# A change to a kernel

A Trainium2 kernel in raw Bass. Each change is traced through the code before it is run; then its result is given, and at the end why.

## The inputs

From the reference program:

~~~python
kernel_name = 'mk_conv_seq_d2_conv_nchw512_25f242'
~~~

The reference program's inputs, by name, type and shape:

~~~text
x: float32 [8, 512, 32, 32]
L0_conv_gamma: float32 [512]
L0_conv_beta: float32 [512]
L0_conv_w_qkv: float32 [1536, 512]
L0_conv_b_qkv: float32 [1536]
L0_conv_w_proj: float32 [512, 512]
L0_conv_b_proj: float32 [512]
L1_conv_gn_gamma: float32 [512]
L1_conv_gn_beta: float32 [512]
L1_conv_q_w: float32 [512, 512]
L1_conv_q_b: float32 [512]
L1_conv_k_w: float32 [512, 512]
L1_conv_k_b: float32 [512]
L1_conv_v_w: float32 [512, 512]
L1_conv_v_b: float32 [512]
L1_conv_proj_w: float32 [512, 512]
L1_conv_proj_b: float32 [512]
~~~

## The kernel

This version passes the check below. Parts that the changes do not touch are left out, as marked.

~~~python
from contextlib import ExitStack
import concourse.bass as bass
from concourse import mybir
ALU = mybir.AluOpType
ACT = mybir.ActivationFunctionType
AX = mybir.AxisListType
F32 = mybir.dt.float32
F32R = mybir.dt.float32r
P = 128
B, C, N = 8, 512, 1024
HEADS, GROUPS = 8, 32
HD = C // HEADS
KT = C // P
MT = N // P
HALF = 512
NH = N // HALF
PAIRS = HEADS // 2
BLK = 2 * MT
GRP = HALF // P
SCALE0 = float(HD) ** -0.5
SCALE1 = float(C) ** -0.5
EPS0, EPS1 = 1e-5, 1e-6
LOWEST = -3.4028234e38
S_PRE = 2 + MT // 2
S_PAIR = BLK + 2 + KT
S_POST = S_PRE + (PAIRS - 1) * S_PAIR + BLK + KT
S_BATCH = S_POST + KT + MT // 2 + MT
T_PAIR = 2 * BLK
T_POST = PAIRS * T_PAIR
T_BATCH = T_POST + 2 + 2 * MT
O_GN1 = 4 * PAIRS
O_GN0 = O_GN1 + 2
O_PV1 = O_GN0 + 2
O_BATCH = O_PV1 + NH * KT
M_BATCH = PAIRS * BLK + MT
R_BATCH = 4 * PAIRS + NH
G_BATCH = 4 * PAIRS
E_PRE, E_PAIR = 4, 6
E_K1 = E_PRE + (PAIRS - 1) * E_PAIR + 2
E_V1 = E_K1 + KT
E_BATCH = E_V1 + MT // 2
GN_STEPS = NH * KT + 4
assert S_BATCH % 2 == 0 and S_PAIR % 2 == 0 and S_POST % 2 == 0 and T_BATCH % 2 == 0 and O_BATCH % 2 == 0
def attention_blocks(nc, x, wq0, wk0, wv0, wp0, wq1, wk1, wv1, wp1, vectors, ident, gmean, out):
    with ExitStack() as ctx:
        def sb(name, shape, dt=F32):
            return ctx.enter_context(nc.sbuf_tensor(name, shape, dt))
        def sem(name):
            return ctx.enter_context(nc.semaphore(name))
        def dram(name, shape):
            return nc.dram_tensor(name, shape, F32, kind="Internal").ap()
        WQK_D = dram("wqk_split", [PAIRS + 1, P, 2 * KT * 2 * P])
        WV_D = dram("wv_split", [P, 2 * KT * C])
        WP_D = dram("wp_split", [PAIRS, P, 2 * C])
        M1_D = dram("m1_split", [P, 2 * KT * C])
        M2_D = dram("m2_split", [P, 2 * KT * C])
        R_D = dram("inverse_sums", [2, GRP, P])
        base = (nc.sbuf_base + 31) // 32 * 32
        sb("arena", [P, 5 * KT * N])
        def at(name, shape, k, dt=F32):
            return nc.alloc_sbuf_tensor_at(name, shape, dt, offset=base + 4 * k)
# ... lines 62 to 66 left out
        xn = at("xn", [P, 2, KT, N], 3 * KT * N, F32R)
        w_raw = at("w_raw", [P, 4, KT, C], 3 * KT * N)
        y = sb("y", [P, KT, N])
        kq = sb("kq", [P, 8, N], F32R)
# ... lines 71 to 73 left out
        wqk = sb("wqk", [P, 2, KT, 2 * P], F32R)
        wp = sb("wp", [P, 2, C], F32R)
# ... lines 76 to 97 left out
        sps = [ctx.enter_context(nc.psum_tensor(f"sps{i}", [P, N], F32)) for i in range(2)]
        tps = [ctx.enter_context(nc.psum_tensor(f"tps{i}", [P, HALF], F32)) for i in range(2)]
        ops = [ctx.enter_context(nc.psum_tensor(f"ops{i}", [P, HALF], F32)) for i in range(2)]
        BQ0, BK0, BV0, BP0, G0, BE0, BQ1, BK1, BV1, BP1, G1, BE1 = range(12)
        KB1, TWC, BO0, BO1 = range(4)
        ptv = pt[:].rearrange("p (l m n) -> p l m n", l=2, m=MT)
        wbig = [pt[:, i * 2 * KT * C:(i + 1) * 2 * KT * C].rearrange("p (l k n) -> p l k n", l=2, k=KT)
                for i in range(2)]
# ... lines 106 to 111 left out
        LOW, HIGH = slice(0, HD), slice(HD, P)
        own = (LOW, HIGH)
        other = (HIGH, LOW)
        s_ready = [sem("s_ready0"), sem("s_ready1")]
        s_free = [sem("s_free0"), sem("s_free1")]
# ... lines 117 to 119 left out
        o_ready = [sem("o_ready0"), sem("o_ready1")]
        o_done = sem("o_done")
# ... lines 122 to 132 left out
        ev_hi = sem("ev_hi")
        first_head = sem("first_head")
        k_dup = sem("k_dup")
# ... lines 136 to 142 left out
        gn_lo = sem("gn_lo")
# ... lines 144 to 146 left out
        wp_in = sem("wp_in")
# ... lines 148 to 159 left out
        p_one = sem("p_one")
        def s_unit(b, u):
            return u % 2, b * (S_BATCH // 2) + u // 2
        def s_pair(b, p, j):
            return j % 2, b * (S_BATCH // 2) + p * (S_PAIR // 2) + (S_PRE + j) // 2
        def o_unit(b, u):
            return u % 2, b * (O_BATCH // 2) + 1 + u // 2
        def o_count(b, u):
            return b * O_BATCH + 2 + u + 1 + 2
        block = ctx.enter_context(nc.Block())
        def halves(t):
            return [t[:, :, h * C:(h + 1) * C] for h in range(2)]
        def split_place(t):
            return t.rearrange("p (l k n) -> p l k n", l=2, k=KT)
# ... lines 174 to 182 left out
        QK_OUT, W_OUT = 2 * 16 * (PAIRS + 1), 16 * (PAIRS + 2)
        @block.sync
        def _(sp):
            def load(dst, w, n):
                sp.dma_start(dst, w.rearrange("(k p) n -> p k n", p=P)).then_inc(w_in[n], 16)
# ... lines 188 to 208 left out
            def store_whole(n, dst, sem):
                sp.dma_start(dst, split[n].bitcast(F32).rearrange("p l k n -> p (l k n)")).then_inc(sem, 16)
# ... lines 211 to 224 left out
            def spread_inverse(c, slot):
                sp.wait_ge(rb_free, c + 1)
                sp.wait_ge(inv_done, c + 1)
                sp.dma_start(R_D[slot].rearrange("g p -> p g"), rinv[:, slot, :],
                             allow_slow_non_contiguous=True).then_inc(r_mid, 16)
                sp.wait_ge(r_mid, 16 * (c + 1))
                src = R_D[slot].rearrange("g p -> (g p)").rearrange("(a n) -> a n", a=1)
                sp.dma_start(rb[:, slot, :], src.broadcast_to([P, HALF])).then_inc(r_in, 16)
            def after_qk(k_unit, q_unit, weights):
                sp.wait_ge(s_free[k_unit[0]], k_unit[1] + 2)
                for t in range(2, 6):
                    a, z = own[t % 2], other[t % 2]
                    sp.dma_start(kq[z, t, :].bitcast(F32), kq[a, t, :].bitcast(F32)).then_inc(k_dup, 16)
                sp.wait_ge(s_ready[q_unit[0]], q_unit[1] + 1)
                sp.dma_start(wqkf, weights).then_inc(wqk_in, 16)
            with sp.Fori(0, B) as b:
# ... lines 241 to 244 left out
                with sp.Fori(0, PAIRS - 1) as p:
                    for g in range(4):
                        spread_inverse(b * R_BATCH + p * 4 + g, g % 2)
                    after_qk(s_pair(b, p, BLK), s_pair(b, p, BLK + 3), WQK_D[p + 2])
                    proj = s_pair(b, p, BLK + 1 + KT)
                    sp.wait_ge(s_ready[proj[0]], proj[1] + 1)
                    sp.dma_start(wpf, WP_D[p + 1]).then_inc(wp_in, 16)
                for g in range(4):
                    spread_inverse(b * R_BATCH + 4 * (PAIRS - 1) + g, g % 2)
                pv = o_unit(b, O_GN1 - 2)
                sp.wait_ge(o_ready[pv[0]], pv[1] + 1)
                sp.dma_start(pt[:, 0:2 * KT * C].bitcast(F32), M1_D).then_inc(m_in, 16)
                sp.dma_start(pt[:, 2 * KT * C:].bitcast(F32), M2_D).then_inc(m_in, 16)
                pv = o_unit(b, O_GN1 - 1)
                sp.wait_ge(y_set, b * KT + KT)
                sp.wait_ge(o_ready[pv[0]], pv[1] + 1)
                sp.dma_start(xin[:], x[bass.ds(following, 1)].rearrange("b p k n -> (b p) k n")).then_inc(x_in, 16)
                proj = s_unit(b, S_POST - 1)
                sp.wait_ge(s_ready[proj[0]], proj[1] + 1)
                sp.dma_start(wpf, WP_D[0]).then_inc(wp_in, 16)
                for h in range(NH):
                    spread_inverse(b * R_BATCH + 4 * PAIRS + h, h)
                    for c in range(KT):
                        if h == NH - 1 and c == KT - 1:
                            bank, n = o_unit(b, O_BATCH - 1)
                            sp.wait_ge(o_ready[bank], n + 1)
                            sp.dma_start(wvf, WV_D).then_inc(wv_in, 16)
                        sp.wait_ge(o_done, o_count(b, O_PV1 + h * KT + c))
                        cols = slice(h * HALF, (h + 1) * HALF)
                        sp.dma_start(out[b, :, c, cols], y[:, c, cols]).then_inc(y_out, 16)
# ... lines 275 to 280 left out
        def _(pe):
            mm = nc.tensor.matmul
            def by_vector(dst, w, col):
                for c in range(KT):
                    for k in range(KT):
                        ins = mm(dst[:, c:c + 1], w[:, k, c * P:(c + 1) * P], vec[:, col, k:k + 1],
                                 start=k == 0, stop=k == KT - 1)
                return ins
            def product(left, right):
                for c in range(KT):
                    for k in range(KT):
                        ins = mm(sps[c // 2][:, c % 2 * HALF:(c % 2 + 1) * HALF],
                                 left[:, k, c * P:(c + 1) * P], right[:, k, :], start=k == 0, stop=k == KT - 1)
                    ins.then_inc(p_mm, 1)
            def s_take(unit):
                pe.wait_ge(s_free[unit[0]], unit[1] + 1)
                return sps[unit[0]]
            def split_mm(dst, left, right):
                n = len(left)
                for k in range(n):
                    for i, (a, w) in enumerate(((0, 0), (0, 1), (1, 0))):
                        ins = mm(dst, left[k][a], right[k][w], start=k == 0 and i == 0,
                                 stop=k == n - 1 and i == 2)
                return ins
            def cut(t, lo, hi):
                return [[t[:, l, k, lo:hi] for l in range(2)] for k in range(KT)]
            def gn_matmul(b, which, u, i):
                bank, n = o_unit(b, u + i)
                pe.wait_ge(o_done, o_count(b, u + i) - 2)
                pe.wait_ge(gn_stat, b * (2 * (KT + 1)) + which * (KT + 1) + KT + i)
                src = mv[:, :, 0] if i == 0 else gs[:, 1, :]
                mm(ops[bank][:, 0:KT], gm[:], src, start=True, stop=True).then_inc(o_ready[bank], 1)
            def two_halves(units, left, right, arrival=None):
                dsts = [s_take(unit) for unit in units]
                for k in range(KT):
                    if arrival is not None:
                        pe.wait_ge(gn_lo, arrival + k + 1)
                    for n, (unit, dst) in enumerate(zip(units, dsts)):
                        for h in range(2):
                            for i, (a, w) in enumerate(((0, 0), (0, 1), (1, 0))):
                                last = mm(dst[:, h * HALF:(h + 1) * HALF], left(n, h, k, a), right(h, k, w),
                                          start=k == 0 and i == 0, stop=k == KT - 1 and i == 2)
                        if k == KT - 1:
                            last.then_inc(s_ready[unit[0]], 1)
            def v_units(b, first, w):
                for m in range(0, MT, 2):
                    two_halves([s_unit(b, first + m // 2)], lambda n, h, k, a: xn[:, a, k, (m + h) * P:(m + h + 1) * P],
                               lambda h, k, l: w[:, l, k, :])
            def channel_units(units, w, los, arrival=None):
                two_halves(units, lambda n, h, k, a: w[:, a, k, los[n]:los[n] + P],
                           lambda h, k, l: xn[:, l, k, h * HALF:(h + 1) * HALF], arrival)
            def scores0(unit, i):
                head, m = i // MT, i % MT
                dst = s_take(unit)
                for h in range(NH):
                    for l in range(2):
                        last = mm(dst[:, h * HALF:(h + 1) * HALF], kq[:, head, m * P:(m + 1) * P],
                                  kq[:, 2 + 2 * l + head, h * HALF:(h + 1) * HALF], start=l == 0, stop=l == 1)
                last.then_inc(s_ready[unit[0]], 1)
            def transposes(t, unit, i):
                pe.wait_ge(s_free[unit[0]], unit[1] + 2)
                for h in range(2):
                    pe.wait_ge(t_done, t + h + 1)
                    for j in range(4):
                        last = nc.tensor.transpose(tps[h][:, j * P:(j + 1) * P],
                                                   pr[:, i % 2, (4 * h + j) * P:(4 * h + j + 1) * P], idn[:])
                    last.then_inc(t_ready[h], 1)
            def pv0(b, p, g, tiles, blocks=range(GRP)):
                lo, hi = blocks[0] * P, blocks[-1] * P + P
                if tiles[0] == 0:
                    if g % 2 == 0:
                        pe.wait_ge(vp_done, b * HEADS + p * 2 + (g // 2 + 1))
                    pe.wait_ge(o_done, b * O_BATCH + p * 4 + (2 + g + 1))
                    pe.wait_ge(t_done, b * T_BATCH + p * T_PAIR + (2 * (GRP * g + blocks[-1] + 1) + 2))
                head = g // 2
                for m in tiles:
                    for l in range(2):
                        last = mm(ops[g % 2][:, lo:hi], vp[:, m, head * P:(head + 1) * P],
                                  pts[g % 2][l][:, m, lo:hi],
                                  start=m == 0 and l == 0, stop=m == MT - 1 and l == 1)
                if tiles[-1] == MT - 1 and blocks[-1] == GRP - 1:
                    last.then_inc(o_ready[g % 2], 1)
            def projection(b, p, h, units):
                pe.wait_ge(o_split, b * G_BATCH + p * 4 + (h + 3 + 1))
                for j, unit in enumerate(units):
                    dst = s_take(unit)
                    for c in range(2):
                        t = 2 * j + c
                        last = split_mm(dst[:, c * HALF:(c + 1) * HALF],
                                        [[wp[:, l, t * P:(t + 1) * P] for l in range(2)]],
                                        [[kq[:, 6 + l, h * HALF:(h + 1) * HALF] for l in range(2)]])
                    last.then_inc(s_ready[unit[0]], 1)
            def pair(b, p, unit_of, more):
                pe.wait_ge(k_dup, b * (64 * PAIRS) + p * 64 + 64)
                scores0(unit_of(0), 0)
                scores0(unit_of(1), 1)
                for i in range(BLK):
                    if i + 2 < BLK:
                        scores0(unit_of(i + 2), i + 2)
                    transposes(b * T_BATCH + p * T_PAIR + 2 * i, unit_of(i), i)
                    if i >= GRP:
                        shares = (0, 3, 6, 8, 8) if i >= BLK - GRP else (0, 2, 4, 6, 8)
                        if shares[i % GRP] < shares[i % GRP + 1]:
                            pv0(b, p, i // GRP - 1, range(shares[i % GRP], shares[i % GRP + 1]))
                if more:
                    pe.wait_ge(wqk_in, b * (16 * PAIRS) + p * 16 + 48)
                    channel_units([unit_of(BLK)], wqk, (P,))
                    pe.wait_ge(wp_in, b * (16 * PAIRS) + p * 16 + 16)
                    projection(b, p, 0, (unit_of(BLK + 1), unit_of(BLK + 2)))
                    pv0(b, p, 3, range(MT))
                    channel_units([unit_of(BLK + 3)], wqk, (0,))
                    projection(b, p, 1, (unit_of(BLK + 4), unit_of(BLK + 5)))
                else:
                    pv0(b, p, 3, range(MT), range(GRP // 2))
                    pv0(b, p, 3, range(MT), range(GRP // 2, GRP))
                    pe.wait_ge(wp_in, b * (16 * PAIRS) + p * 16 + 16)
                    projection(b, p, 0, (unit_of(BLK), unit_of(BLK + 1)))
                    projection(b, p, 1, (unit_of(BLK + 2), unit_of(BLK + 3)))
            pe.wait_ge(w_in[M1], 32)
            product(wk1_raw, wq1_raw)
            pe.wait_ge(c_in, 16 * 3)
# ... lines 402 to 417 left out
            with pe.Fori(0, B) as b:
                pe.wait_ge(p_vec, 7 + 2 * KT)
                pe.wait_ge(wqk_in, b * (16 * PAIRS) + 32)
                channel_units([s_unit(b, 0), s_unit(b, 1)], wqk, (P, 0), b * (2 * KT))
                pe.wait_ge(wv_in, b * 16 + 16)
                v_units(b, 2, wbig[0])
                with pe.Fori(0, PAIRS - 1) as p:
                    pair(b, p, lambda j: s_pair(b, p, j), True)
                pair(b, PAIRS - 1, lambda j: s_unit(b, S_PRE + (PAIRS - 1) * S_PAIR + j), False)
                gn_matmul(b, 1, O_GN1, 0)
                gn_matmul(b, 1, O_GN1, 1)
                pe.wait_ge(m_in, b * 32 + 32)
                for c in range(0, KT, 2):
                    channel_units([s_unit(b, S_POST + c), s_unit(b, S_POST + c + 1)], wbig[0],
                                  (c * P, c * P + P), b * (2 * KT) + KT if c == 0 else None)
                for h in range(NH):
                    pe.wait_ge(t_done, b * T_BATCH + (T_POST + h + 1))
                    split_mm(tps[h][:], cut(tw, 0, P), cut(xn, h * HALF, (h + 1) * HALF)).then_inc(t_ready[h], 1)
                v_units(b, S_POST + KT, wbig[1])
                def scores1(i):
                    unit = s_unit(b, S_POST + KT + MT // 2 + i)
                    dst = s_take(unit)
                    for h in range(NH):
                        last = split_mm(dst[:, h * HALF:(h + 1) * HALF], cut(xn, i * P, (i + 1) * P),
                                        [[kq[:, l * KT + k, h * HALF:(h + 1) * HALF] for l in range(2)]
                                         for k in range(KT)])
                    last.then_inc(s_ready[unit[0]], 1)
# ... lines 445 to 474 left out
        def _(act):
            def hi_of(dst, src, bias, sem, scale=1.0):
                nc.scalar.activation(dst, src, ACT.Identity, bias=bias, scale=scale).then_inc(sem, 1)
            def group_norm(b, src, which):
                act.wait_ge(gn_coef, b * 2 + (which + 1))
                for k in range(KT):
                    hi_of(xn[:, 0, k, :], src[:, k, :], gs[:, 3, k:k + 1], gn_hi, gs[:, 6, k:k + 1])
            def filled(unit):
                act.wait_ge(s_ready[unit[0]], unit[1] + 1)
                return sps[unit[0]]
            def exp(i, m, unit, free):
                act.wait_ge(maxed, m + 1)
                if free is not None:
                    act.wait_ge(t_ready[1], free)
                nc.scalar.activation(pr[:, i % 2, :], sps[unit[0]][:], ACT.Exp, bias=nmax[:, i % 4:i % 4 + 1],
                                     accum_out=rsum[:, i // GRP % 2, i % GRP:i % GRP + 1]).then_inc(s_free[unit[0]], 1)
            def p_hi(t, i, buf):
                for h in range(2):
                    act.wait_ge(t_ready[h], t + 1)
                    dst = pts[buf][0][:, 4 * h:4 * h + 4, i % GRP * P:(i % GRP + 1) * P]
                    nc.scalar.activation(dst, tps[h][:].rearrange("p (m n) -> p m n", m=4),
                                         ACT.Identity, bias=0.0).then_inc(hi_done, 1)
            def move(b, p, g):
                e = g // 2
                act.wait_ge(o_ready[g % 2], b * (O_BATCH // 2) + p * 2 + (1 + g // 2 + 1))
                act.wait_ge(o_done, b * O_BATCH + p * 4 + (2 + g + 2))
                nc.scalar.activation(otmp[own[e], :], ops[g % 2][other[e], :], ACT.Identity,
                                     bias=0.0).then_inc(o_moved, 1)
            def v_hi(p, e):
                src = v32x[:, :, p, e] if isinstance(p, int) else v32[:, :, bass.ds(p * 2 * HD + e * HD, HD)]
                nc.scalar.activation(vpx[:, :, 3 * e, :], src, ACT.Identity, bias=0.0).then_inc(ev_hi, 1)
            def qk_hi(unit, slot, col, p):
                src = filled(unit)
                for e in range(2):
                    bias = vec[own[e], col, p:p + 1] if isinstance(p, int) else vec[own[e], col, bass.ds(p, 1)]
                    hi_of(kq[own[e], slot + e, :], src[own[e], :], bias, ev_hi)
            def pair(b, p, unit_of, more):
                tn = b * (T_BATCH // 2) + p * BLK
                m = b * M_BATCH + p * BLK
                exp(0, m, unit_of(0), None)
                exp(1, m + 1, unit_of(1), None)
                for i in range(BLK):
                    g = i // GRP
                    if i % GRP == 0:
                        act.wait_ge(o_ready[g % 2], b * (O_BATCH // 2) + p * 2 + (1 + g // 2))
                    if i == GRP:
                        act.wait_ge(y_set, b * KT + KT)
                    if i == BLK - 1:
                        move(b, p, 2)
                    p_hi(tn + i, i, g % 2)
                    if i + 2 < BLK:
                        exp(i + 2, m + i + 2, unit_of(i + 2), tn + i + 1)
                    if i >= 2 * GRP and i % GRP == 0:
                        move(b, p, g - 2)
                    if i in (0, GRP):
                        v_hi(p, i // GRP)
                if more:
                    qk_hi(unit_of(BLK), 2, BK0, p + 1)
                move(b, p, 3)
                act.wait_ge(rb_free, b * R_BATCH + p * 4 + (3 + 3))
                cols = slice(HALF, 2 * HALF)
                nc.scalar.activation(kq[own[1], 6, cols], osum[own[1], :], ACT.Identity, bias=0.0).then_inc(o3_hi, 1)
                if more:
                    qk_hi(unit_of(BLK + 3), 0, BQ0, p + 1)
            def merged_hi(n, done, k):
                act.wait_ge(p_mm, done + k + 1)
                nc.scalar.activation(split[n][:, 0, k, :], sps[k // 2][:, k % 2 * HALF:(k % 2 + 1) * HALF],
                                     ACT.Identity, bias=0.0, scale=scales.get(n, 1.0)).then_inc(w_hi[n], 1)
            for k in range(KT):
                if k == 0:
                    act.wait_ge(c_in, 16 * 3)
                merged_hi(M1, 0, k)
            act.wait_ge(x_in, 16)
# ... lines 548 to 596 left out
        def _(dve):
# ... lines 598 to 606 left out
            def lo_part(n, k, src, sem, by=1):
                dve.wait_ge(w_hi[n], k + 1)
                op.scalar_tensor_tensor(out=split[n][:, 1, k, :], in0=src, scalar=scales.get(n, 1.0),
                                        in1=split[n][:, 0, k, :].bitcast(F32), op0=ALU.mult,
                                        op1=ALU.subtract).then_inc(sem, by)
            def split_weight(n):
                dve.wait_ge(w_in[n], 16)
                for k in range(KT):
                    op.tensor_scalar(split[n][:, 0, k, :], raw[n][:, k, :], scales.get(n, 1.0), None,
                                     ALU.mult).then_inc(w_hi[n], 1)
                    if n == WV0:
                        lo_part(n, k, raw[n][:, k, :], wv_in, 16 // KT)
                    else:
                        lo_part(n, k, raw[n][:, k, :], w_lo[n])
            def split_merged(n, ks):
                for k in ks:
                    lo_part(n, k, sps[k // 2][:, k % 2 * HALF:(k % 2 + 1) * HALF],
                            s_free[k // 2] if n == M2 and k % 2 == 1 else w_lo[n])
# ... lines 625 to 637 left out
            def filled(unit):
                dve.wait_ge(s_ready[unit[0]], unit[1] + 1)
                return sps[unit[0]]
            def gn_stats(src, k, h):
                op.bn_stats(bst[:, k, h, :], src[:, k, h * HALF:(h + 1) * HALF]).then_inc(gn_step, 1)
            def gn_mean(b, which):
                dve.wait_ge(gn_step, b * (2 * GN_STEPS) + (which * GN_STEPS + NH * KT))
                op.memset(spare[:, 6:7], 0.0)
                for k in range(KT):
                    op.bn_aggr(mv[:, k, :], bst[:, k, :, :].rearrange("p h s -> p (h s)")).then_inc(gn_stat, 1)
# ... lines 648 to 658 left out
            def gn_variance(b, u, eps):
                bank, n = o_unit(b, u + 1)
                dve.wait_ge(o_ready[bank], n + 1)
                op.tensor_scalar(gs[:, 5, :], ops[bank][:, 0:KT], eps, None, ALU.add).then_inc(o_done, 1)
            def gn_coefficients(b, which, u, gamma, beta):
                step0 = b * (2 * GN_STEPS) + (which * GN_STEPS + NH * KT)
                dve.wait_ge(gn_pow, b * 2 + (which + 1))
                op.tensor_tensor(gs[:, 6, :], gs[:, 7, :], vec[:, gamma, :], ALU.mult).then_inc(gn_step, 1)
                dve.wait_ge(o_done, o_count(b, u))
                dve.wait_ge(gn_step, step0 + 3)
                op.tensor_tensor(gs[:, 4, :], gs[:, 2, :], gs[:, 6, :], ALU.mult).then_inc(gn_step, 1)
                dve.wait_ge(gn_step, step0 + 4)
                op.tensor_tensor(gs[:, 3, :], vec[:, beta, :], gs[:, 4, :], ALU.subtract).then_inc(gn_coef, 1)
                dve.wait_ge(gn_coef, b * 2 + (which + 1))
            def gn_apply(b, which, src, k):
                done = b * (2 * KT) + (which * KT + k)
                if k >= 2:
                    dve.wait_ge(gn_lo, done - 1)
                op.tensor_scalar(pr[:, k % 2, :], src[:, k, :], gs[:, 6, k:k + 1], gs[:, 3, k:k + 1],
                                 ALU.mult, ALU.add).then_inc(gn_val, 1)
                dve.wait_ge(gn_val, done + 1)
                dve.wait_ge(gn_hi, done + 1)
                op.tensor_tensor(xn[:, 1, k, :], pr[:, k % 2, :], xn[:, 0, k, :].bitcast(F32),
                                 ALU.subtract).then_inc(gn_lo, 1)
            def lo_of(dst, src, bias, hi, sem):
                op.scalar_tensor_tensor(out=dst, in0=src, scalar=bias, in1=hi.bitcast(F32), op0=ALU.add,
                                        op1=ALU.subtract).then_inc(sem, 1)
            def vec_of(col, e, p):
                return vec[own[e], col, p:p + 1] if isinstance(p, int) else vec[own[e], col, bass.ds(p, 1)]
            def k_lo(unit, e0, p):
                src = filled(unit)
                for e in range(2):
                    dve.wait_ge(ev_hi, e0 + e + 1)
                    lo_of(kq[own[e], 4 + e, :], src[own[e], :], vec_of(BK0, e, p), kq[own[e], 2 + e, :],
                          s_free[unit[0]] if e else first_head)
            def q_lo(unit, e0, p):
                src = filled(unit)
                for e in range(2):
                    dve.wait_ge(ev_hi, e0 + e + 1)
                    lo_of(kq[other[e], e, :], src[own[e], :], vec_of(BQ0, e, p), kq[own[e], e, :],
                          s_free[unit[0]] if e else first_head)
            def v_lo(e0, p, e):
                src = v32x[:, :, p, e] if isinstance(p, int) else v32[:, :, bass.ds(p * 2 * HD + e * HD, HD)]
                dve.wait_ge(ev_hi, e0 + 1)
                op.tensor_tensor(vpx[:, :, 1 + e, :], src, vpx[:, :, 3 * e, :].bitcast(F32),
                                 ALU.subtract).then_inc(vp_done, 1)
            def row_max(unit, m, i):
                src = filled(unit)
                op.tensor_reduce(out=nmax[:, i % 4:i % 4 + 1], in_=src[:], axis=AX.X, op=ALU.max,
                                 negate=True).then_inc(maxed, 1)
            def p_lo_part(m, i, buf):
                for h in range(2):
                    dve.wait_ge(hi_done, m * 2 + h + 1)
                    cols = slice(i % GRP * P, (i % GRP + 1) * P)
                    hi, lo = (t[:, 4 * h:4 * h + 4, cols] for t in pts[buf])
                    op.tensor_tensor(lo, tps[h][:].rearrange("p (m n) -> p m n", m=4), hi.bitcast(F32),
                                     ALU.subtract).then_inc(t_done, 1)
            def inverse(unit, i, sent=None):
                if sent is not None:
                    dve.wait_ge(r_mid, sent)
                dve.wait_ge(s_free[unit[0]], unit[1] + 2)
                slot = i // GRP % 2
                op.reciprocal(rinv[:, slot, :], rsum[:, slot, :]).then_inc(inv_done, 1)
            def joined(b, p, g):
                e = g // 2
                c = b * G_BATCH + p * 4 + g
                dve.wait_ge(o_moved, c + 1)
                dve.wait_ge(o_split, c + 1)
                op.tensor_tensor(osum[own[e], :], ops[g % 2][own[e], :], otmp[own[e], :], ALU.add).then_inc(o_done, 1)
            def add_projection(h, j, unit):
                cols = slice(h * HALF, (h + 1) * HALF)
                src = filled(unit)
                two = y[:, 2 * j:2 * j + 2, cols]
                op.tensor_tensor(two, src[:].rearrange("p (c n) -> p c n", c=2), two, ALU.add).then_inc(s_free[unit[0]], 1)
            def added_stats(h, j, unit):
                dve.wait_ge(s_free[unit[0]], unit[1] + 2)
                for c in range(2):
                    gn_stats(y, 2 * j + c, h)
            def pair(b, p, unit_of, more):
                m = b * M_BATCH + p * BLK
                row_max(unit_of(0), m, 0)
                row_max(unit_of(1), m + 1, 1)
                for i in range(BLK):
                    if i + 2 < BLK:
                        row_max(unit_of(i + 2), m + i + 2, i + 2)
                    if i > 2 * GRP and i % GRP == 1:
                        joined(b, p, i // GRP - 2)
                    if i == BLK - 1:
                        joined(b, p, 2)
                    if i in (1, GRP + 1):
                        v_lo(b * E_BATCH + p * E_PAIR + (E_PRE + i // GRP), p, i // GRP)
                    if i % GRP == GRP - 1:
                        g = i // GRP
                        inverse(unit_of(i), i, b * (16 * R_BATCH) + p * 64 + 16 * (g - 1) if g >= 2 else None)
                    p_lo_part(m + i, i, i // GRP % 2)
                dve.wait_ge(y_set, b * KT + KT)
                e0 = b * E_BATCH + p * E_PAIR + (E_PRE + 2)
                if more:
                    k_lo(unit_of(BLK), e0, p + 1)
                    add_projection(0, 0, unit_of(BLK + 1))
                    add_projection(0, 1, unit_of(BLK + 2))
                joined(b, p, 3)
                w, cols = own[1], slice(HALF, 2 * HALF)
                dve.wait_ge(o_done, b * O_BATCH + p * 4 + (2 + 3 + 3))
                dve.wait_ge(r_in, b * (16 * R_BATCH) + p * 64 + 64)
                op.tensor_tensor(osum[w, :], osum[w, :], rb[w, 1, :], ALU.mult).then_inc(rb_free, 1)
                if not more:
                    add_projection(0, 0, unit_of(BLK))
                dve.wait_ge(rb_free, b * R_BATCH + p * 4 + (3 + 3))
                dve.wait_ge(o3_hi, b * PAIRS + p + 1)
                op.tensor_tensor(kq[w, 7, cols], osum[w, :], kq[w, 6, cols].bitcast(F32), ALU.subtract).then_inc(o_split, 1)
                if more:
                    q_lo(unit_of(BLK + 3), e0 + 2, p + 1)
                    add_projection(1, 0, unit_of(BLK + 4))
                    add_projection(1, 1, unit_of(BLK + 5))
                else:
                    add_projection(0, 1, unit_of(BLK + 1))
                    added_stats(0, 0, unit_of(BLK))
                    add_projection(1, 0, unit_of(BLK + 2))
                    add_projection(1, 1, unit_of(BLK + 3))
                    added_stats(0, 1, unit_of(BLK + 1))
                    added_stats(1, 0, unit_of(BLK + 2))
                    added_stats(1, 1, unit_of(BLK + 3))
            dve.wait_ge(x_in, 16)
            for k in range(KT):
                for h in range(NH):
# ... lines 785 to 805 left out
            dve.wait_ge(p_mm, 2 * KT + 3)
            op.tensor_tensor(der[:, BO1, :], tps[0][:, 0:KT], vec[:, BP1, :], ALU.add).then_inc(p_vec, 1)
            with dve.Fori(0, B) as b:
                k_lo(s_unit(b, 0), b * E_BATCH, 0)
                q_lo(s_unit(b, 1), b * E_BATCH + 2, 0)
                with dve.Fori(0, PAIRS - 1) as p:
                    pair(b, p, lambda j: s_pair(b, p, j), True)
                pair(b, PAIRS - 1, lambda j: s_unit(b, S_PRE + (PAIRS - 1) * S_PAIR + j), False)
                gn_mean(b, 1)
# ... lines 815 to 835 left out
                def row_max1(i):
                    unit = s_unit(b, S_POST + KT + MT // 2 + i)
                    src = filled(unit)
                    op.memset(spare[:, 7:8], 0.0)
                    op.tensor_tensor_reduce(out=src[:], in0=src[:], in1=trow[:], scale=1.0, scalar=LOWEST,
                                            op0=ALU.add, op1=ALU.max,
                                            accum_out=rmax[:, i % 4:i % 4 + 1]).then_inc(raw_max, 1)
                    dve.wait_ge(raw_max, b * MT + i + 1)
                    op.tensor_scalar(nmax[:, i % 4:i % 4 + 1], rmax[:, i % 4:i % 4 + 1], -1.0, None,
                                     ALU.mult).then_inc(maxed, 1)
# ... lines 846 to 892 left out
        def _(pool):
            op = nc.gpsimd
            def group_norm(b, u):
                pool.wait_ge(o_done, o_count(b, u + 1))
                op.tensor_tensor(gs[:, 7, :], gs[:, 5, :], expo[:], ALU.pow).then_inc(gn_pow, 1)
            def pair(b, p):
                for g in range(3):
                    c = b * (3 * PAIRS) + p * 3 + g
                    w = own[g // 2]
                    cols = slice(g % 2 * HALF, (g % 2 + 1) * HALF)
                    pool.wait_ge(o_done, b * O_BATCH + p * 4 + (2 + g + 3))
                    pool.wait_ge(r_in, b * (16 * R_BATCH) + p * 64 + 16 * (g + 1))
                    op.tensor_tensor(kq[w, 6, cols], osum[w, :], rb[w, g % 2, :], ALU.mult).then_inc(o_hi, 1)
                    pool.wait_ge(o_hi, c + 1)
                    op.tensor_tensor(osum[w, :], osum[w, :], rb[w, g % 2, :], ALU.mult).then_inc(rb_free, 1)
                    pool.wait_ge(rb_free, b * R_BATCH + p * 4 + (g + 3))
                    op.tensor_tensor(kq[w, 7, cols], osum[w, :], kq[w, 6, cols].bitcast(F32),
                                     ALU.subtract).then_inc(o_split, 1)
            pool.wait_ge(p_one, 2)
            for n, s in enumerate((o_split, rb_free, rb_free)):
                op.memset(pspare[:, n:n + 1], 0.0).then_inc(s, 1)
# ... lines 914 to 920 left out
def kernel(**inputs):
# ... lines 922 to 925 left out
    def arr(name):
        return _np.asarray(inputs[name])
    def column(a):
        return _np.ascontiguousarray(a.reshape(-1, P).T)
# ... lines 930 to 942 left out
    for name, a in given.items():
        a = _np.ascontiguousarray(a)
        arrays[f"in_{name}"] = a
        args[name] = nc.dram_tensor(f"in_{name}", a.shape, _mybir.dt.from_np(a.dtype), kind="ExternalInput").ap()
    args["out"] = nc.dram_tensor("out_x", (B, P, KT, N), _mybir.dt.float32, kind="ExternalOutput").ap()
# ... lines 948 to 952 left out
~~~

## The check

Each version is built for the chip and then run in the instruction-level simulator with its race detector on. The run must end, and the outputs must be finite and agree with the reference within bounds. A version can fail by a data race, a semaphore race, a deadlock, NaN or inf, wrong values, a read of memory that it has not written, or a refusal by the build. The simulator fills memory that was never written with NaN and refuses most reads of bytes that still belong to an earlier tile.

## Change 1, to the kernel above

~~~diff
--- before.py
+++ after.py
@@ -22,13 +22,14 @@
 EPS0, EPS1 = 1e-5, 1e-6
 LOWEST = -3.4028234e38
 S_PRE = 2 + MT // 2
-S_PAIR = BLK + 2 + KT
-S_POST = S_PRE + (PAIRS - 1) * S_PAIR + BLK + KT
+S_PAIR = BLK + 2
+S_POST = S_PRE + (PAIRS - 1) * S_PAIR + BLK
 S_BATCH = S_POST + KT + MT // 2 + MT
 T_PAIR = 2 * BLK
 T_POST = PAIRS * T_PAIR
 T_BATCH = T_POST + 2 + 2 * MT
-O_GN1 = 4 * PAIRS
+O_PAIR = 4 + NH * KT
+O_GN1 = O_PAIR * PAIRS
 O_GN0 = O_GN1 + 2
 O_PV1 = O_GN0 + 2
 O_BATCH = O_PV1 + NH * KT
@@ -164,6 +165,10 @@
             return j % 2, b * (S_BATCH // 2) + p * (S_PAIR // 2) + (S_PRE + j) // 2
         def o_unit(b, u):
             return u % 2, b * (O_BATCH // 2) + 1 + u // 2
+        def o_pair(b, p, u):
+            return u % 2, b * (O_BATCH // 2) + p * (O_PAIR // 2) + (1 + u // 2)
+        def o_pair_count(b, p, u):
+            return b * O_BATCH + p * O_PAIR + (2 + u + 1 + 2)
         def o_count(b, u):
             return b * O_BATCH + 2 + u + 1 + 2
         block = ctx.enter_context(nc.Block())
@@ -245,22 +250,22 @@
                 with sp.Fori(0, PAIRS - 1) as p:
                     for g in range(4):
                         spread_inverse(b * R_BATCH + p * 4 + g, g % 2)
-                    after_qk(s_pair(b, p, BLK), s_pair(b, p, BLK + 3), WQK_D[p + 2])
-                    proj = s_pair(b, p, BLK + 1 + KT)
-                    sp.wait_ge(s_ready[proj[0]], proj[1] + 1)
+                    after_qk(s_pair(b, p, BLK), s_pair(b, p, BLK + 1), WQK_D[p + 2])
+                    proj = o_pair(b, p, O_PAIR - 1)
+                    sp.wait_ge(o_ready[proj[0]], proj[1] + 1)
                     sp.dma_start(wpf, WP_D[p + 1]).then_inc(wp_in, 16)
                 for g in range(4):
                     spread_inverse(b * R_BATCH + 4 * (PAIRS - 1) + g, g % 2)
-                pv = o_unit(b, O_GN1 - 2)
+                pv = o_unit(b, (PAIRS - 1) * O_PAIR + 2)
                 sp.wait_ge(o_ready[pv[0]], pv[1] + 1)
                 sp.dma_start(pt[:, 0:2 * KT * C].bitcast(F32), M1_D).then_inc(m_in, 16)
                 sp.dma_start(pt[:, 2 * KT * C:].bitcast(F32), M2_D).then_inc(m_in, 16)
-                pv = o_unit(b, O_GN1 - 1)
+                pv = o_unit(b, (PAIRS - 1) * O_PAIR + 3)
                 sp.wait_ge(y_set, b * KT + KT)
                 sp.wait_ge(o_ready[pv[0]], pv[1] + 1)
                 sp.dma_start(xin[:], x[bass.ds(following, 1)].rearrange("b p k n -> (b p) k n")).then_inc(x_in, 16)
-                proj = s_unit(b, S_POST - 1)
-                sp.wait_ge(s_ready[proj[0]], proj[1] + 1)
+                proj = o_unit(b, O_GN1 - 1)
+                sp.wait_ge(o_ready[proj[0]], proj[1] + 1)
                 sp.dma_start(wpf, WP_D[0]).then_inc(wp_in, 16)
                 for h in range(NH):
                     spread_inverse(b * R_BATCH + 4 * PAIRS + h, h)
@@ -310,25 +315,27 @@
                 pe.wait_ge(gn_stat, b * (2 * (KT + 1)) + which * (KT + 1) + KT + i)
                 src = mv[:, :, 0] if i == 0 else gs[:, 1, :]
                 mm(ops[bank][:, 0:KT], gm[:], src, start=True, stop=True).then_inc(o_ready[bank], 1)
-            def two_halves(units, left, right, arrival=None):
+            def two_halves(units, left, right, order):
                 dsts = [s_take(unit) for unit in units]
-                for k in range(KT):
+                for n, k, arrival in order:
                     if arrival is not None:
-                        pe.wait_ge(gn_lo, arrival + k + 1)
-                    for n, (unit, dst) in enumerate(zip(units, dsts)):
-                        for h in range(2):
-                            for i, (a, w) in enumerate(((0, 0), (0, 1), (1, 0))):
-                                last = mm(dst[:, h * HALF:(h + 1) * HALF], left(n, h, k, a), right(h, k, w),
-                                          start=k == 0 and i == 0, stop=k == KT - 1 and i == 2)
-                        if k == KT - 1:
-                            last.then_inc(s_ready[unit[0]], 1)
+                        pe.wait_ge(gn_lo, arrival)
+                    for h in range(2):
+                        for i, (a, w) in enumerate(((0, 0), (0, 1), (1, 0))):
+                            last = mm(dsts[n][:, h * HALF:(h + 1) * HALF], left(n, h, k, a), right(h, k, w),
+                                      start=k == 0 and i == 0, stop=k == KT - 1 and i == 2)
+                    if k == KT - 1:
+                        last.then_inc(s_ready[units[n][0]], 1)
             def v_units(b, first, w):
                 for m in range(0, MT, 2):
                     two_halves([s_unit(b, first + m // 2)], lambda n, h, k, a: xn[:, a, k, (m + h) * P:(m + h + 1) * P],
-                               lambda h, k, l: w[:, l, k, :])
-            def channel_units(units, w, los, arrival=None):
+                               lambda h, k, l: w[:, l, k, :], [(0, k, None) for k in range(KT)])
+            def channel_units(units, w, los, order):
                 two_halves(units, lambda n, h, k, a: w[:, a, k, los[n]:los[n] + P],
-                           lambda h, k, l: xn[:, l, k, h * HALF:(h + 1) * HALF], arrival)
+                           lambda h, k, l: xn[:, l, k, h * HALF:(h + 1) * HALF], order)
+            def channel_unit(unit, w, lo, arrival=None):
+                channel_units([unit], w, (lo,), [(0, k, None if arrival is None else arrival + k + 1)
+                                                 for k in range(KT)])
             def scores0(unit, i):
                 head, m = i // MT, i % MT
                 dst = s_take(unit)
@@ -350,7 +357,7 @@
                 if tiles[0] == 0:
                     if g % 2 == 0:
                         pe.wait_ge(vp_done, b * HEADS + p * 2 + (g // 2 + 1))
-                    pe.wait_ge(o_done, b * O_BATCH + p * 4 + (2 + g + 1))
+                    pe.wait_ge(o_done, b * O_BATCH + p * O_PAIR + (2 + g + 1))
                     pe.wait_ge(t_done, b * T_BATCH + p * T_PAIR + (2 * (GRP * g + blocks[-1] + 1) + 2))
                 head = g // 2
                 for m in tiles:
@@ -360,20 +367,14 @@
                                   start=m == 0 and l == 0, stop=m == MT - 1 and l == 1)
                 if tiles[-1] == MT - 1 and blocks[-1] == GRP - 1:
                     last.then_inc(o_ready[g % 2], 1)
-            def projection(b, p, h, units):
+            def projection(b, p, h):
                 pe.wait_ge(o_split, b * G_BATCH + p * 4 + (h + 3 + 1))
-                for j, unit in enumerate(units):
-                    dst = s_take(unit)
-                    for c in range(2):
-                        t = 2 * j + c
-                        last = split_mm(dst[:, c * HALF:(c + 1) * HALF],
-                                        [[wp[:, l, t * P:(t + 1) * P] for l in range(2)]],
-                                        [[kq[:, 6 + l, h * HALF:(h + 1) * HALF] for l in range(2)]])
-                    last.then_inc(s_ready[unit[0]], 1)
+                for c in range(KT):
+                    u = 4 + h * KT + c
+                    pe.wait_ge(o_done, o_pair_count(b, p, u) - 2)
+                    split_mm(ops[u % 2][:], [[wp[:, l, c * P:(c + 1) * P] for l in range(2)]],
+                             [[kq[:, 6 + l, h * HALF:(h + 1) * HALF] for l in range(2)]]).then_inc(o_ready[u % 2], 1)
             def pair(b, p, unit_of, more):
-                pe.wait_ge(k_dup, b * (64 * PAIRS) + p * 64 + 64)
-                scores0(unit_of(0), 0)
-                scores0(unit_of(1), 1)
                 for i in range(BLK):
                     if i + 2 < BLK:
                         scores0(unit_of(i + 2), i + 2)
@@ -384,18 +385,18 @@
                             pv0(b, p, i // GRP - 1, range(shares[i % GRP], shares[i % GRP + 1]))
                 if more:
                     pe.wait_ge(wqk_in, b * (16 * PAIRS) + p * 16 + 48)
-                    channel_units([unit_of(BLK)], wqk, (P,))
-                    pe.wait_ge(wp_in, b * (16 * PAIRS) + p * 16 + 16)
-                    projection(b, p, 0, (unit_of(BLK + 1), unit_of(BLK + 2)))
+                    channel_unit(unit_of(BLK), wqk, P)
+                    channel_unit(unit_of(BLK + 1), wqk, 0)
                     pv0(b, p, 3, range(MT))
-                    channel_units([unit_of(BLK + 3)], wqk, (0,))
-                    projection(b, p, 1, (unit_of(BLK + 4), unit_of(BLK + 5)))
+                    pe.wait_ge(k_dup, b * (64 * PAIRS) + p * 64 + 128)
+                    scores0(unit_of(BLK + 2), 0)
+                    scores0(unit_of(BLK + 3), 1)
                 else:
                     pv0(b, p, 3, range(MT), range(GRP // 2))
                     pv0(b, p, 3, range(MT), range(GRP // 2, GRP))
-                    pe.wait_ge(wp_in, b * (16 * PAIRS) + p * 16 + 16)
-                    projection(b, p, 0, (unit_of(BLK), unit_of(BLK + 1)))
-                    projection(b, p, 1, (unit_of(BLK + 2), unit_of(BLK + 3)))
+                pe.wait_ge(wp_in, b * (16 * PAIRS) + p * 16 + 16)
+                projection(b, p, 0)
+                projection(b, p, 1)
             pe.wait_ge(w_in[M1], 32)
             product(wk1_raw, wq1_raw)
             pe.wait_ge(c_in, 16 * 3)
@@ -418,18 +419,25 @@
             with pe.Fori(0, B) as b:
                 pe.wait_ge(p_vec, 7 + 2 * KT)
                 pe.wait_ge(wqk_in, b * (16 * PAIRS) + 32)
-                channel_units([s_unit(b, 0), s_unit(b, 1)], wqk, (P, 0), b * (2 * KT))
+                channel_unit(s_unit(b, 0), wqk, P, b * (2 * KT))
+                channel_unit(s_unit(b, 1), wqk, 0)
                 pe.wait_ge(wv_in, b * 16 + 16)
                 v_units(b, 2, wbig[0])
+                pe.wait_ge(k_dup, b * (64 * PAIRS) + 64)
+                scores0(s_unit(b, S_PRE), 0)
+                scores0(s_unit(b, S_PRE + 1), 1)
                 with pe.Fori(0, PAIRS - 1) as p:
                     pair(b, p, lambda j: s_pair(b, p, j), True)
                 pair(b, PAIRS - 1, lambda j: s_unit(b, S_PRE + (PAIRS - 1) * S_PAIR + j), False)
                 gn_matmul(b, 1, O_GN1, 0)
                 gn_matmul(b, 1, O_GN1, 1)
                 pe.wait_ge(m_in, b * 32 + 32)
-                for c in range(0, KT, 2):
-                    channel_units([s_unit(b, S_POST + c), s_unit(b, S_POST + c + 1)], wbig[0],
-                                  (c * P, c * P + P), b * (2 * KT) + KT if c == 0 else None)
+                arrival = b * (2 * KT) + KT
+                channel_units([s_unit(b, S_POST), s_unit(b, S_POST + 1)], wbig[0], (0, P),
+                              [(0, 0, arrival + 1), (1, 0, None), (0, 1, arrival + 2), (1, 1, None),
+                               (0, 2, arrival + 3), (0, 3, arrival + 4), (1, 2, None), (1, 3, None)])
+                for c in range(2, KT):
+                    channel_unit(s_unit(b, S_POST + c), wbig[0], c * P)
                 for h in range(NH):
                     pe.wait_ge(t_done, b * T_BATCH + (T_POST + h + 1))
                     split_mm(tps[h][:], cut(tw, 0, P), cut(xn, h * HALF, (h + 1) * HALF)).then_inc(t_ready[h], 1)
@@ -496,8 +504,8 @@
                                          ACT.Identity, bias=0.0).then_inc(hi_done, 1)
             def move(b, p, g):
                 e = g // 2
-                act.wait_ge(o_ready[g % 2], b * (O_BATCH // 2) + p * 2 + (1 + g // 2 + 1))
-                act.wait_ge(o_done, b * O_BATCH + p * 4 + (2 + g + 2))
+                act.wait_ge(o_ready[g % 2], b * (O_BATCH // 2) + p * (O_PAIR // 2) + (1 + g // 2 + 1))
+                act.wait_ge(o_done, b * O_BATCH + p * O_PAIR + (2 + g + 2))
                 nc.scalar.activation(otmp[own[e], :], ops[g % 2][other[e], :], ACT.Identity,
                                      bias=0.0).then_inc(o_moved, 1)
             def v_hi(p, e):
@@ -516,7 +524,7 @@
                 for i in range(BLK):
                     g = i // GRP
                     if i % GRP == 0:
-                        act.wait_ge(o_ready[g % 2], b * (O_BATCH // 2) + p * 2 + (1 + g // 2))
+                        act.wait_ge(o_ready[g % 2], b * (O_BATCH // 2) + p * (O_PAIR // 2) + (1 + g // 2))
                     if i == GRP:
                         act.wait_ge(y_set, b * KT + KT)
                     if i == BLK - 1:
@@ -530,12 +538,11 @@
                         v_hi(p, i // GRP)
                 if more:
                     qk_hi(unit_of(BLK), 2, BK0, p + 1)
+                    qk_hi(unit_of(BLK + 1), 0, BQ0, p + 1)
                 move(b, p, 3)
                 act.wait_ge(rb_free, b * R_BATCH + p * 4 + (3 + 3))
                 cols = slice(HALF, 2 * HALF)
                 nc.scalar.activation(kq[own[1], 6, cols], osum[own[1], :], ACT.Identity, bias=0.0).then_inc(o3_hi, 1)
-                if more:
-                    qk_hi(unit_of(BLK + 3), 0, BQ0, p + 1)
             def merged_hi(n, done, k):
                 act.wait_ge(p_mm, done + k + 1)
                 nc.scalar.activation(split[n][:, 0, k, :], sps[k // 2][:, k % 2 * HALF:(k % 2 + 1) * HALF],
@@ -725,19 +732,16 @@
                 dve.wait_ge(o_moved, c + 1)
                 dve.wait_ge(o_split, c + 1)
                 op.tensor_tensor(osum[own[e], :], ops[g % 2][own[e], :], otmp[own[e], :], ALU.add).then_inc(o_done, 1)
-            def add_projection(h, j, unit):
-                cols = slice(h * HALF, (h + 1) * HALF)
-                src = filled(unit)
-                two = y[:, 2 * j:2 * j + 2, cols]
-                op.tensor_tensor(two, src[:].rearrange("p (c n) -> p c n", c=2), two, ALU.add).then_inc(s_free[unit[0]], 1)
-            def added_stats(h, j, unit):
-                dve.wait_ge(s_free[unit[0]], unit[1] + 2)
-                for c in range(2):
-                    gn_stats(y, 2 * j + c, h)
+            def add_projection(b, p, h, c):
+                bank, n = o_pair(b, p, 4 + h * KT + c)
+                there = y[:, c, h * HALF:(h + 1) * HALF]
+                dve.wait_ge(o_ready[bank], n + 1)
+                op.tensor_tensor(there, ops[bank][:], there, ALU.add).then_inc(o_done, 1)
+            def added_stats(b, p, h, c):
+                dve.wait_ge(o_done, o_pair_count(b, p, 4 + h * KT + c))
+                gn_stats(y, c, h)
             def pair(b, p, unit_of, more):
                 m = b * M_BATCH + p * BLK
-                row_max(unit_of(0), m, 0)
-                row_max(unit_of(1), m + 1, 1)
                 for i in range(BLK):
                     if i + 2 < BLK:
                         row_max(unit_of(i + 2), m + i + 2, i + 2)
@@ -755,30 +759,33 @@
                 e0 = b * E_BATCH + p * E_PAIR + (E_PRE + 2)
                 if more:
                     k_lo(unit_of(BLK), e0, p + 1)
-                    add_projection(0, 0, unit_of(BLK + 1))
-                    add_projection(0, 1, unit_of(BLK + 2))
+                    q_lo(unit_of(BLK + 1), e0 + 2, p + 1)
                 joined(b, p, 3)
                 w, cols = own[1], slice(HALF, 2 * HALF)
-                dve.wait_ge(o_done, b * O_BATCH + p * 4 + (2 + 3 + 3))
+                dve.wait_ge(o_done, b * O_BATCH + p * O_PAIR + (2 + 3 + 3))
                 dve.wait_ge(r_in, b * (16 * R_BATCH) + p * 64 + 64)
                 op.tensor_tensor(osum[w, :], osum[w, :], rb[w, 1, :], ALU.mult).then_inc(rb_free, 1)
-                if not more:
-                    add_projection(0, 0, unit_of(BLK))
+                if more:
+                    row_max(unit_of(BLK + 2), m + BLK, 0)
+                else:
+                    add_projection(b, p, 0, 0)
                 dve.wait_ge(rb_free, b * R_BATCH + p * 4 + (3 + 3))
                 dve.wait_ge(o3_hi, b * PAIRS + p + 1)
                 op.tensor_tensor(kq[w, 7, cols], osum[w, :], kq[w, 6, cols].bitcast(F32), ALU.subtract).then_inc(o_split, 1)
                 if more:
-                    q_lo(unit_of(BLK + 3), e0 + 2, p + 1)
-                    add_projection(1, 0, unit_of(BLK + 4))
-                    add_projection(1, 1, unit_of(BLK + 5))
-                else:
-                    add_projection(0, 1, unit_of(BLK + 1))
-                    added_stats(0, 0, unit_of(BLK))
-                    add_projection(1, 0, unit_of(BLK + 2))
-                    add_projection(1, 1, unit_of(BLK + 3))
-                    added_stats(0, 1, unit_of(BLK + 1))
-                    added_stats(1, 0, unit_of(BLK + 2))
-                    added_stats(1, 1, unit_of(BLK + 3))
+                    add_projection(b, p, 0, 0)
+                for c in range(1, KT):
+                    add_projection(b, p, 0, c)
+                    if more and c == 1:
+                        row_max(unit_of(BLK + 3), m + BLK + 1, 1)
+                for c in range(KT):
+                    add_projection(b, p, 1, c)
+                    if not more and c > 0:
+                        added_stats(b, p, 0, c - 1)
+                if not more:
+                    added_stats(b, p, 0, KT - 1)
+                    for c in range(KT):
+                        added_stats(b, p, 1, c)
             dve.wait_ge(x_in, 16)
             for k in range(KT):
                 for h in range(NH):
@@ -808,6 +815,8 @@
             with dve.Fori(0, B) as b:
                 k_lo(s_unit(b, 0), b * E_BATCH, 0)
                 q_lo(s_unit(b, 1), b * E_BATCH + 2, 0)
+                row_max(s_unit(b, S_PRE), b * M_BATCH, 0)
+                row_max(s_unit(b, S_PRE + 1), b * M_BATCH + 1, 1)
                 with dve.Fori(0, PAIRS - 1) as p:
                     pair(b, p, lambda j: s_pair(b, p, j), True)
                 pair(b, PAIRS - 1, lambda j: s_unit(b, S_PRE + (PAIRS - 1) * S_PAIR + j), False)
@@ -900,7 +909,7 @@
                     c = b * (3 * PAIRS) + p * 3 + g
                     w = own[g // 2]
                     cols = slice(g % 2 * HALF, (g % 2 + 1) * HALF)
-                    pool.wait_ge(o_done, b * O_BATCH + p * 4 + (2 + g + 3))
+                    pool.wait_ge(o_done, b * O_BATCH + p * O_PAIR + (2 + g + 3))
                     pool.wait_ge(r_in, b * (16 * R_BATCH) + p * 64 + 16 * (g + 1))
                     op.tensor_tensor(kq[w, 6, cols], osum[w, :], rb[w, g % 2, :], ALU.mult).then_inc(o_hi, 1)
                     pool.wait_ge(o_hi, c + 1)
~~~

### Trace

1. Inventory of the hunks.
   - Constants: `S_PAIR` = 18, `S_POST` = 6+54+16 = 76, `O_PAIR` = 12, `O_GN1` = 48, `O_BATCH` = 60.
   - New `o_pair` and `o_pair_count` helpers address ops banks and `o_ready`/`o_done`.
   - SP: `after_qk` now uses units BLK and BLK+1. The wp reload waits on `o_ready`, and the M1/M2/x loads use new `o_unit` numbers.
   - PE: `two_halves` takes an explicit order. Projections move from sps to ops. The next pair's first two `scores0` move to the tail of the pair.
   - PE batch body: `k_dup` wait plus two `scores0` before the pair loop, and a reordered M1 product.
   - ACT: new `O_PAIR` strides, and `qk_hi` of q moves before `move(b, p, 3)`.
   - DVE: projection adds read ops and increment `o_done`. `row_max` 0 and 1 move to the previous tail, and `q_lo` moves earlier.
   - Pool: the `o_done` stride changes.

2. Parity and unit numbers. S_BATCH = 76+4+4+8 = 92, S_PAIR = 18, S_POST = 76, T_BATCH and O_BATCH = 60 are all even, so the assert holds. `s_pair(b,p,18)` gives index 9p+(6+18)//2 = 9p+12. The next trip's `s_pair(b,p+1,0)` gives 9(p+1)+3 = 9p+12, the same bank and index. For p=2 the tail's unit 60 equals `s_unit(b, S_PRE + 3*18)`. ACT's `exp(0, m, unit_of(0))` therefore names the bank that the earlier tail filled.

3. ops counts. `o_count(b,u)` = 60b+u+5 is the level after unit u is consumed. Projection c of half h is u = 4+4h+c, from 4 to 11.
   - PE waits `o_pair_count - 2`, the previous user of the same bank. For u=4 that is unit 2, `joined(...,2)`; for u=5 it is unit 3, `joined(...,3)`.
   - DVE's `o_pair` wait of index n+1 matches `o_ready` base 1+u//2+6p.
   - The next pair's g=0 waits 12(p+1)+3 = 12p+15, which is `o_pair_count` of u=10. That is the last bank-0 projection, consumed.
   - Pool's g=0 wait is 12p+5 = `o_pair_count(0)`. The new strides agree everywhere printed.

4. Bank capacity and operands. `ops[bank][:]` is [128,512] fp32, one 2 KiB bank. `split_mm` writes 512 columns there with `start` on the first of three matmuls. DVE reads one PSUM input and one SBUF input, y, which is legal. In the projections, a partial bank shared by two groups does not occur.

5. SP reloads. `wpf` is overwritten after `o_ready` of u=11, the last reader of wp, since matmuls complete in program order. M1_D waits unit 38 (g=2) and overwrites pt's first half; M2_D rides the same wait. Does g=3 still read the second half then? In the last pair the old `O_GN1 - 2` also meant g=2 of that pair, unit 14 of the old 16. M2_D goes to `pt[:, 2*KT*C:]`, whose relation to `pts[1]` is set in a left-out line. The ordering of this pair of loads is unaltered by the diff.

6. nmax and rsum. The tail's `row_max(unit_of(BLK + 2), m + BLK, 0)` writes nmax column 0, last read by exp 12. Filling BLK+2 needs BLK freed, BLK needed unit 14 freed by exp 14, and exp 14 follows exp 12 on strict FIFO ScalarE. Column 1 closes likewise through unit 15 and BLK+1. The `maxed` count continues as m+BLK+1, equal to the next pair's m+1.

7. Deadlock at the tail. PE order is K unit 16, Q unit 17, pv0 g=3, scores 18, scores 19, projections. DVE order is `k_lo`, `q_lo`, `joined` 3, multiply, `row_max` 18, split, add 0, add 1, `row_max` 19, adds. ACT does `qk_hi` K, `qk_hi` Q, `move` 3, o3_hi. `joined` 3 needs pv0 g=3, which PE issues with only `t_done` and `o_done` waits already due. Projection u=6 needs add u=4, which is ahead of `row_max` 19. No cycle appears.

8. kq reuse at the tail, writes against the old readers. ACT's q hi goes into slots 0 and 1 after `filled(unit_of(BLK + 1))`. All sixteen `scores0` of the current pair precede unit 17 on PE, and MATMULs complete in program order. That direction is closed by `s_ready`.

9. kq at the tail, writes against the new readers. `scores0(unit_of(BLK + 2), 0)` reads `kq[:, head, ...]` with head 0, over all 128 partitions. The LOW half of slot 0 is written by ACT in `qk_hi(unit_of(BLK + 1), 0, BQ0, p + 1)`. The HIGH half is written by DVE in `q_lo`, as `kq[other[e], e, :]` with e=0. Which wait puts PE behind those two writes? The candidates, with p=0, b=0:
   - `s_take(unit_of(18))`: bank 0, index 12, so `s_free[0] >= 13`. The last bank-0 unit before it is BLK (index 11), freed by `k_lo`. `q_lo` releases bank 1.
   - `k_dup >= 128`: SP issues those DMAs after `s_free[k_unit[0]] >= k_unit[1]+2`, again `k_lo` only. They copy slots 2 to 5. SP waits on the q unit only after issuing them, and on `s_ready`, not on its release.
   - pv0 g=3: `o_done >= 6` is `joined` 1, and `t_done >= 34` is `p_lo_part` 15. Both precede `k_lo` in DVE's order.
   - `wqk_in`, waited before the channel units, is older still.
   None covers `q_lo` e=0 or the ACT write. `q_lo` e=0 increments `first_head`, which no printed PE line waits for.

10. Was this edge present before? The old next-pair unit 0 took bank 0 after unit BLK+4. `add_projection(1, 0, unit_of(BLK + 4))` freed it and stood behind `q_lo` on DVE, and DVE's own wait on `ev_hi` covered ACT. With BLK+4 gone, that cover is gone. At the batch start, by contrast, v unit 3 takes bank 1 after unit 1, freed by `q_lo`, so `scores0(s_unit(b, S_PRE), 0)` stays ordered. In the tail, `scores0(unit_of(BLK + 3), 1)` waits on bank 1 and is ordered too, but it is issued after the exposed one.

11. Would the delay of the duplicate DMAs supply the order? The Trainium skill's DMA page gives about 2 µs fixed cost per transfer, so q may well have landed in time. That is timing and not a semaphore edge. The skill's architecture page says engines run in parallel and synchronise only through semaphores. The pair is a write by ScalarE or VectorE and a read by TensorE of the same SBUF bytes with nothing between.

12. Remaining places. The M1 order list visits k = 0..3 once for each of n=0 and n=1. The arrivals +1, +2, +3, +4 each precede the first use of that k. `channel_unit(s_unit(b, 1), wqk, 0)` without arrival follows the k=3 wait of unit 0. `added_stats` waits `o_done` of its own add. These close.

13. Forecast: the counters and queues agree, so the run should not hang. The fault met first is the unordered read of kq slot 0 by the first early `scores0` in the tail of pair 0, against `qk_hi` and `q_lo` of the next pair's q. The race detector should report it. Values might come out right by timing.

Verdict before the run: it fails with a data race (chance of passing: 8 in 100).

### Result

The version failed with a data race.

~~~text
RaceCondition: Single-core race (core 0)
READ(kq) without proper synchronization with prior op WRITE(kq) which is Activation instruction #80, but this READ is only synchronized with Activation instructions through #79.
Prior Instruction I-2984 : ACT Activation out=[dt.float32r@kq_set:[[8192, 64], [1, 1024]]] in=[dt.float32@sps1_set:[[1024, 64], [1, 1024]], dt.float32@vec_set:R[Activation_tmp_2982][[48, 64], [1, 1]], 1, 0] func=ActivationFunctionType.Identity  update:S[ev_hi]++1
Current Instruction I-1192 :  PE Matmult wait:S[s_free0]>=R[PE_tmp_1189] out=[dt.float32@sps0_set:[[1024, 128], [1, 512]]] in=[dt.float32r@kq_set+2048:[[8192, 128], [1, 512]], dt.float32r@kq_set:[[8192, 128], [1, 128]]] start_tensor_calc=True stop_tensor_calc=False tile_size=(128, 128) tile_position=(0, 0) 
~~~

## Trying a fix

Step 9 found this fault. Activation #80 is `qk_hi` filling the LOW half of `kq` slot 0 from `sps1`; PE I-1192, waiting only on `s_free0`, is the tail's first `scores0`. PE must wait for unit BLK+1's release, which follows `q_lo` and its `ev_hi` waits.

~~~diff
--- before.py
+++ after.py
@@ -390,4 +390,6 @@
                     pv0(b, p, 3, range(MT))
                     pe.wait_ge(k_dup, b * (64 * PAIRS) + p * 64 + 128)
+                    q_unit = unit_of(BLK + 1)
+                    pe.wait_ge(s_free[q_unit[0]], q_unit[1] + 2)
                     scores0(unit_of(BLK + 2), 0)
                     scores0(unit_of(BLK + 3), 1)
~~~

Unit BLK+1 has bank 1, index 9p+11 in a batch, so the wait asks for 9p+13, the count that the second `q_lo` operation supplies. Both ACT writes and both DVE writes then precede the scores. The same count is already required by `s_take` of BLK+3, and `q_lo` needs nothing issued later by PE, so no cycle arises. The remaining risk is a second fault at a left-out counter or load. Chance of passing: 86 in 100.

The patched version passed the check.

The pass confirms that the added wait orders the first early `scores0` behind `q_lo`, and that it brings no deadlock; the patched version was not run on a chip. It cures the fault and keeps the early scores in the tail. What it gives up: head 0 now also waits for `q_lo` with e=1, which writes only slot 1.

## Why change 1 failed

The deciding rule is from the Trainium skill's architecture page: engines are ordered only through semaphores. Before the change, the next pair's first scores took their bank after unit BLK+4, whose release by `add_projection(1, 0, unit_of(BLK + 4))` stood behind `q_lo`. A chip has the same hazard: a slow Q path can give stale `kq`. The duplicate DMA may hide it (not run).

The trace in hindsight. The trace's forecast was right. Step 9 decided it by listing the waits ahead of the early `scores0` and finding that none reaches past `k_lo`; step 10 gave the lost cover. The message confirms the ACT half; the DVE half in `q_lo` is not named, but the same added wait orders it. Step 5 rested on left-out lines for the placement of `pts[1]`; the patched version passes with those loads unchanged, so the check raised nothing there. The pass also agrees with the counts of step 3 and with the absence of a cycle in step 7. Step 11's timing remark remains not run.

To carry over. When a consumer is moved ahead into another unit of a rotating pair of PSUM tensors, list for each operand the writer and the release or other semaphore count that proves it finished; an earlier release of the other tensor does not prove it.
